# Start-up of the long-convolution stage: filter kernel built and stored in two channel halves, scratch buffers reordered, early loads and warm-up matmuls moved

A Trainium2 kernel in raw Bass, reviewed for correctness before it was run.

## The reference

~~~python
import numpy as np
import jax
import jax.numpy as jnp
def _softmax(x, axis=-1):
    return jax.nn.softmax(x, axis=axis)
def _gelu(x):
    return jax.nn.gelu(x, approximate=True)
def _silu(x):
    return jax.nn.silu(x)
def _sigmoid(x):
    return jax.nn.sigmoid(x)
def _layernorm(x, axis=-1, eps=1e-05):
    m = jnp.mean(x, axis=axis, keepdims=True)
    v = jnp.var(x, axis=axis, keepdims=True)
    return (x - m) / jnp.sqrt(v + eps)
def _scatter_add(tgt, idx, src, axis=0):
    return tgt.at[idx].add(src)
def _segment_sum(src, seg, n):
    return jax.ops.segment_sum(src, seg, n)
kernel_name = 'mk_cond_resid_d4_seqx_r8_130fcc'
def setup_inputs(seed: int=0):
    np.random.seed(seed)
    _w = jnp.asarray
    def _rec_inputs():
        import jax
        import jax.numpy as jnp
        _rk = jax.random.key(seed)
        x = -0.0003929 + 0.9999 * jax.random.normal(jax.random.fold_in(_rk, 1), (128, 32, 512), jnp.float32)
        _lenS = 32 - jax.random.randint(jax.random.fold_in(_rk, 7), (128,), 0, max(1, 32 // 4) + 1, jnp.int32)
        _lenS2 = 32 - jax.random.randint(jax.random.fold_in(_rk, 8), (128,), 0, max(1, 32 // 4) + 1, jnp.int32)
        itok_B_78_3631 = jax.random.randint(jax.random.fold_in(_rk, 11), (128,), 78, 454, jnp.int32)
        itok_B_0_15 = jax.random.randint(jax.random.fold_in(_rk, 12), (128,), 0, 16, jnp.int32)
        itok_B_2_6 = jax.random.randint(jax.random.fold_in(_rk, 13), (128,), 2, 7, jnp.int32)
        return (x, itok_B_78_3631, itok_B_0_15, itok_B_2_6)
    x, itok_B_78_3631, itok_B_0_15, itok_B_2_6 = _rec_inputs()
    def _L0_cond_setup():
        import math
        import jax, jax.numpy as jnp
        import numpy as np
        B, H, N, L = (16, 32, 64, 512)
        DT_MIN, DT_MAX = (0.001, 0.1)
        def _get_kernel(log_dt, C, log_A_real, A_imag, length):
            dt = jnp.exp(log_dt)
            Cc = C[..., 0] + 1j * C[..., 1]
            A = -jnp.exp(log_A_real) + 1j * A_imag
            dtA = A * dt[:, None]
            Ct = Cc * (jnp.exp(dtA) - 1.0) / A
            P = dtA[:, :, None] * jnp.arange(length, dtype=jnp.float32)
            K = 2.0 * jnp.einsum('hn,hnl->hl', Ct, jnp.exp(P)).real
            return K
        key = jax.random.key(seed)
        ks = jax.random.split(key, 5)
        u = jax.random.normal(ks[0], (B, H, L), dtype=jnp.float32)
        log_dt = jax.random.uniform(ks[1], (H,), dtype=jnp.float32) * (math.log(DT_MAX) - math.log(DT_MIN)) + math.log(DT_MIN)
        C = jax.random.normal(ks[2], (H, N, 2), dtype=jnp.float32)
        log_A_real = jnp.log(0.5 * jnp.ones((H, N), dtype=jnp.float32))
        A_imag = math.pi * jnp.broadcast_to(jnp.arange(N, dtype=jnp.float32), (H, N))
        D = jax.random.normal(ks[3], (H,), dtype=jnp.float32)
        length = jax.random.randint(ks[4], (B,), 1, L + 1, dtype=jnp.int32)
        return {'u': u, 'log_dt': log_dt, 'C': C, 'log_A_real': log_A_real, 'A_imag': A_imag, 'D': D, 'length': length}
    _L0_cond_all = _L0_cond_setup()
    _L0_cond_in = {k: v for k, v in _L0_cond_all.items() if k in ('log_dt', 'C', 'log_A_real', 'A_imag', 'D')}
    del _L0_cond_all
    def _L1_cond_setup():
        import jax, jax.numpy as jnp
        import numpy as np
        B, C, T = (64, 32, 512)
        S, D = (16, 32)
        key = jax.random.key(seed)
        k1, k2, k3 = jax.random.split(key, 3)
        x = jax.random.normal(k1, (B, C, T), dtype=jnp.float32)
        condition = jax.random.randint(k2, (B,), 0, S, dtype=jnp.int64)
        bound = float(np.sqrt(6.0 / C))
        weights = jax.random.uniform(k3, (S, C, D), dtype=jnp.float32, minval=-bound, maxval=bound)
        return {'x': x, 'condition': condition, 'weights': weights}
    _L1_cond_all = _L1_cond_setup()
    _L1_cond_in = {k: v for k, v in _L1_cond_all.items() if k in ('weights',)}
    del _L1_cond_all
    def _L2_cond_setup():
        import jax, jax.numpy as jnp
        import numpy as np
        NUM_CONDITIONS = 16
        IN_CH = 32
        OUT_CH = 32
        B = 64
        T = 512
        key = jax.random.key(seed)
        k_x, k_w, k_c = jax.random.split(key, 3)
        x = jax.random.normal(k_x, (B, IN_CH, T), dtype=jnp.float32)
        bound = float(np.sqrt(6.0 / IN_CH))
        weights = jax.random.uniform(k_w, (NUM_CONDITIONS, IN_CH, OUT_CH), dtype=jnp.float32, minval=-bound, maxval=bound)
        condition = jax.random.randint(k_c, (B,), 0, NUM_CONDITIONS, dtype=jnp.int64)
        return {'x': x, 'weights': weights, 'condition': condition}
    _L2_cond_all = _L2_cond_setup()
    _L2_cond_in = {k: v for k, v in _L2_cond_all.items() if k in ('weights',)}
    del _L2_cond_all
    def _L3_cond_setup():
        import jax, jax.numpy as jnp
        import numpy as np
        B, N, H, F = (4, 64, 512, 1376)
        L, R, RANK = (1, 16, 16)
        SCALE = 0.5
        key = jax.random.key(seed)
        ks = jax.random.split(key, 12)
        nrm = lambda k, shape, fan: jax.random.normal(k, shape, jnp.float32) * fan ** (-0.5)
        inp = {'x': jax.random.normal(ks[0], (B, N, H), jnp.float32), 'W_gate': nrm(ks[1], (F, H), H), 'W_up': nrm(ks[2], (F, H), H), 'W_down': nrm(ks[3], (H, F), F), 'A_gate': nrm(ks[4], (L, R, RANK, H), H), 'B_gate': nrm(ks[5], (L, R, F, RANK), RANK), 'A_up': nrm(ks[6], (L, R, RANK, H), H), 'B_up': nrm(ks[7], (L, R, F, RANK), RANK), 'A_down': nrm(ks[8], (L, R, RANK, F), F), 'B_down': nrm(ks[9], (L, R, H, RANK), RANK), 'lora_indices': jax.random.randint(ks[10], (B,), 0, R), 'layer_idx': 0}
        return inp
    _L3_cond_all = _L3_cond_setup()
    _L3_cond_in = {k: v for k, v in _L3_cond_all.items() if k in ('W_gate', 'W_up', 'W_down', 'A_gate', 'B_gate', 'A_up', 'B_up', 'A_down', 'B_down')}
    del _L3_cond_all
    return {'x': x, 'itok_B_78_3631': itok_B_78_3631, 'itok_B_0_15': itok_B_0_15, 'itok_B_2_6': itok_B_2_6, 'L0_cond_log_dt': _L0_cond_in['log_dt'], 'L0_cond_C': _L0_cond_in['C'], 'L0_cond_log_A_real': _L0_cond_in['log_A_real'], 'L0_cond_A_imag': _L0_cond_in['A_imag'], 'L0_cond_D': _L0_cond_in['D'], 'L1_cond_weights': _L1_cond_in['weights'], 'L2_cond_weights': _L2_cond_in['weights'], 'L3_cond_W_gate': _L3_cond_in['W_gate'], 'L3_cond_W_up': _L3_cond_in['W_up'], 'L3_cond_W_down': _L3_cond_in['W_down'], 'L3_cond_A_gate': _L3_cond_in['A_gate'], 'L3_cond_B_gate': _L3_cond_in['B_gate'], 'L3_cond_A_up': _L3_cond_in['A_up'], 'L3_cond_B_up': _L3_cond_in['B_up'], 'L3_cond_A_down': _L3_cond_in['A_down'], 'L3_cond_B_down': _L3_cond_in['B_down']}
def reference(x, itok_B_78_3631, itok_B_0_15, itok_B_2_6, L0_cond_log_dt, L0_cond_C, L0_cond_log_A_real, L0_cond_A_imag, L0_cond_D, L1_cond_weights, L2_cond_weights, L3_cond_W_gate, L3_cond_W_up, L3_cond_W_down, L3_cond_A_gate, L3_cond_B_gate, L3_cond_A_up, L3_cond_B_up, L3_cond_A_down, L3_cond_B_down):
    import jax
    import jax.numpy as jnp
    def _L0_cond_ref(u, log_dt, C, log_A_real, A_imag, D, length):
        import math
        import jax, jax.numpy as jnp
        import numpy as np
        B, H, N, L = (16, 32, 64, 512)
        DT_MIN, DT_MAX = (0.001, 0.1)
        def _get_kernel(log_dt, C, log_A_real, A_imag, length):
            dt = jnp.exp(log_dt)
            Cc = C[..., 0] + 1j * C[..., 1]
            A = -jnp.exp(log_A_real) + 1j * A_imag
            dtA = A * dt[:, None]
            Ct = Cc * (jnp.exp(dtA) - 1.0) / A
            P = dtA[:, :, None] * jnp.arange(length, dtype=jnp.float32)
            K = 2.0 * jnp.einsum('hn,hnl->hl', Ct, jnp.exp(P)).real
            return K
        Bq, Hq, Lq = u.shape
        K = _get_kernel(log_dt, C, log_A_real, A_imag, Lq)
        n = 2 * Lq
        kf = jnp.fft.rfft(K, n=n)
        uf = jnp.fft.rfft(u, n=n)
        y = jnp.fft.irfft(uf * kf[None], n=n)[..., :Lq]
        y = y + u * D[:, None]
        mask = (jnp.arange(Lq)[None, :] < length[:, None]).astype(u.dtype)
        return y * mask[:, None, :]
    def _L1_cond_ref(x, condition, weights):
        import jax, jax.numpy as jnp
        import numpy as np
        B, C, T = (64, 32, 512)
        S, D = (16, 32)
        W = weights[condition]
        return jnp.einsum('bct,bcd->bdt', x, W)
    def _L2_cond_ref(x, weights, condition):
        import jax, jax.numpy as jnp
        import numpy as np
        NUM_CONDITIONS = 16
        IN_CH = 32
        OUT_CH = 32
        B = 64
        T = 512
        W = weights[condition]
        return jnp.einsum('bct,bcd->bdt', x, W)
    def _L3_cond_ref(x, W_gate, W_up, W_down, A_gate, B_gate, A_up, B_up, A_down, B_down, lora_indices, layer_idx):
        import jax, jax.numpy as jnp
        import numpy as np
        B, N, H, F = (4, 64, 512, 1376)
        L, R, RANK = (1, 16, 16)
        SCALE = 0.5
        def lora_add(base, inp, A, B):
            Ab = A[layer_idx][lora_indices]
            Bb = B[layer_idx][lora_indices]
            t = jnp.einsum('bri,bni->bnr', Ab, inp)
            return base + jnp.einsum('bor,bnr->bno', Bb, t) * SCALE
        gate = lora_add(jnp.einsum('bnh,fh->bnf', x, W_gate), x, A_gate, B_gate)
        up = lora_add(jnp.einsum('bnh,fh->bnf', x, W_up), x, A_up, B_up)
        act = jax.nn.silu(gate) * up
        down = lora_add(jnp.einsum('bnf,hf->bnh', act, W_down), act, A_down, B_down)
        return down
    x = x + _L0_cond_ref(x, L0_cond_log_dt, L0_cond_C, L0_cond_log_A_real, L0_cond_A_imag, L0_cond_D, itok_B_78_3631)
    x = x + _L1_cond_ref(x, itok_B_0_15, L1_cond_weights)
    x = x + _L2_cond_ref(x, L2_cond_weights, itok_B_0_15)
    x = x + _L3_cond_ref(x, L3_cond_W_gate, L3_cond_W_up, L3_cond_W_down, L3_cond_A_gate, L3_cond_B_gate, L3_cond_A_up, L3_cond_B_up, L3_cond_A_down, L3_cond_B_down, itok_B_2_6, 0)
    return x
_drawn_inputs = setup_inputs
def setup_inputs(seed=0):
    import zlib
    import numpy as np
    out = dict(_drawn_inputs(seed))
    spreads = {'L0_cond_log_A_real': (-0.6931471824645996, 0.2)}
    factors = {}
    for name, (base, spread) in spreads.items():
        noise = np.random.default_rng([zlib.crc32(name.encode()), seed]).standard_normal(out[name].shape)
        drawn = base * np.exp(spread * noise) if base else spread * noise
        out[name] = jnp.asarray(drawn.astype(out[name].dtype))
    for name, factor in factors.items():
        out[name] = (out[name] * factor).astype(out[name].dtype)
    return out
~~~

## The kernel before

This version passed the check below.

Parts that the change does not touch are left out, as marked.

~~~python
import math
from contextlib import ExitStack
import concourse.bass as bass
from concourse import mybir
ALU = mybir.AluOpType
ACT = mybir.ActivationFunctionType
F32 = mybir.dt.float32
F32R = mybir.dt.float32r
I32 = mybir.dt.int32
SP, ACTE = mybir.EngineType.SP, mybir.EngineType.Activation
B, C, T = 128, 32, 512
NS = 64
NCOND = 16
F = 1376
NA, RANK = 16, 16
P = 128
KT = T // P
FT = -(-F // P)
FTAIL = F - (FT - 1) * P
FP = FT * P
UI, UN = 32, T // 32
GB = P // C
NG = 2
BB = NG * GB
TB = BB * C
NBLK = B // BB
WGU = 2 * KT * FP
TN = GB * C
NT = B // GB
PAIRS = ((8, 11), (0, 4), (4, 8))
FW = {q: min(b * P, F) - a * P for q, (a, b) in enumerate(PAIRS)}
NAG = 2 * GB * RANK
KW = 2 * F + NAG
OFF_U = F + NAG
NAD = GB * RANK
DW = NAD + T + NAD
DH = (NAD + T) // 2
WA, WAD, WB, WBD = RANK * 2 * KT, RANK * FT, FT * 2 * P, T
WDJ = ((0, 4), (4, 8), (8, 11))
NW = 2 * KT + len(WDJ)
ROUND = 12582912.0
PIC = 3.1415925
C1 = 6.28125
C2 = 2.0 * math.pi - C1
L1 = 0.693359375
L2 = math.log(2.0) - L1
K_ID, K_BLK = 0, 128
K_N = 384
K_T, K_PU, K_PV, K_S = 0, 512, 528, 560
K_PN = 568
NTP = 4
NUW = 6
NWE, NUE = 6, 10
NW_KF, NW_T, NW_MLP = 4, 40, 30
UCOLS, VCOLS = C * UN, C * UI
X_SB = UCOLS
X_SBH = UCOLS + C
X_V = UCOLS + 2 * C
X_COS = X_V + VCOLS
X_CB = X_COS + UCOLS
X_N = X_CB + C
def cond_resid_kernel(nc, xT, x, lens, idx, ssm, dskip, cst, cstp, w1t, w2, wall, ta, tad, tb, tbd, out):
    kpad = nc.dram_tensor("kpad", (C, P + T), F32, kind="Internal").ap()
    x1p = nc.dram_tensor("x1p", (B * C, T), F32, kind="Internal").ap()
    tm_d = nc.dram_tensor("tm_d", (NCOND, C, 2, C), F32, kind="Internal").ap()
    x1p_bct = x1p.rearrange("(b c) t -> b c t", c=C)
    ctx = ExitStack()
    with ctx:
        def sem(name):
            return ctx.enter_context(nc.semaphore(name))
        def sbin(stack):
            return lambda name, shape, dt=F32: stack.enter_context(nc.sbuf_tensor(name, shape, dt))
        ps = ctx.enter_context(nc.psum_tensor("ps", [P, 8, 512], F32))
        gub = [ps[:, n, :] for n in range(4)]
        atp = ps[:, 4, :]
        misc = ps[:, 5, :]
        acc = [ps[:, 6 + n, 0:DH] for n in range(2)]
        yp = [ps[:, n, :] for n in range(4)]
        kp = [ps[0:UN, 6 + n, :] for n in range(2)]
        wmp = ps[0:C, 5, :]
        def split_buffers(name, shape):
# ... lines 82 to 94 left out
        with ExitStack() as early:
            ua = sbin(early)("ua", [P, NUW, 2, KT * B])
        wd_hi = sbin(ctx)("wd_hi", [P, FT, DW], F32R)
        with ExitStack() as early:
            ub = sbin(early)("ub", [P, NUW, 2, KT * B])
        with ExitStack() as raw_only:
            wd_raw = sbin(raw_only)("wd_raw", [P, FT, DW])
# ... lines 102 to 105 left out
        sb = sbin(prep)
        wms = sb("wms", [C, NCOND, 2, C])
        w1s = sb("w1s", [C, NCOND, C])
        w2s = sb("w2s", [C, NCOND, C])
        prep.close()
        sb = sbin(ctx)
        brs = [sb("braw0", [P, 4 * 2 * P])]
        bdraw = sb("bdraw", [P, T])
        mask = sb("mask", [P, GB * RANK])
        agraw = sb("agraw", [P, GB * WA])
        adraw = sb("adraw", [P, GB * WAD])
        x1_hi, xa, x1_lo = split_buffers("x1", [P, T])
        x1s = [x1_hi, x1_lo]
        xb = sb("xb", [P, T])
        prep = ExitStack()
        sb = sbin(prep)
        csp = sb("csp", [P, K_PN])
        pk = sb("pk", [P, 5, C])
        dsk = sb("dsk", [1, C])
        xs = sb("xs", [P, X_N])
        kk = sb("kk", [P, X_N])
        ex = sb("ex", [P, C, UN + UI])
        sm = sb("sm", [P, 24, C])
        two_k = sb("two_k", [P, 2, C], I32)
        zer = sb("zer", [C, P])
        kf = sb("kf", [UN, C, UI])
        prep.close()
        conv = ExitStack()
        sb = sbin(conv)
        tr = sb("tr", [P, NTP, 2, T])
        yo = sb("yo", [P, 2, 2, T])
        ux = sb("ux", [P, C // 2 - 2 * NUW, 2, KT * B])
        conv.close()
        sb = sbin(ctx)
        brs.append(sb("braw1", [P, 4 * 2 * P]))
        bst = sb("bst", [P, 2, 4 * 2 * P], F32R)
        bdst = sb("bdst", [P, T], F32R)
        x3n = sb("x3n", [P, 2, T])
        x3s = [sb("x3_hi", [P, KT, TN], F32R), sb("x3_lo", [P, KT, TN], F32R)]
        act_t = sb("act_t", [P, T])
        ats = [sb("at_hi", [P, T], F32R), sb("at_lo", [P, T], F32R)]
        tm = sb("tm", [P, 2, P])
        ts2 = [sb("t_hi", [P, 2, P], F32R), sb("t_lo", [P, 2, P], F32R)]
        tdm = sb("tdm", [P, P])
        tds = [sb("td_hi", [P, P], F32R), sb("td_lo", [P, P], F32R)]
        outb = sb("outb", [P, T])
        names = """pk cst cstp small lens w12 zer kf kout wm wms tst tt0 tt1 tt2 tt3 x0
            a1 da dch ph tg kuv kps whi wlo wlv y
            ev yst0 yst1 wz msk
            xin xsum x1hi x1lo wbd x3mm x3n x3t x3hi x3lo
            ag aghi aglo ad adhi adlo b0 b1 bhi blo bd bdhi bdlo
            bfree la tm tmt thi2 tlo2 gu silu mul att ahi alo td tdm tdt tdhi tdlo accd evac ost""".split() + [
            f"wl{n}" for n in range(NW)] + [f"u{q}" for q in range(C // 2)]
        s = {n: sem("s_" + n) for n in names}
        def at(eng, value):
            return value if isinstance(value, int) else eng.snap(value)
        ident = cs[:, K_ID:K_ID + P]
        tvals = csp[:, K_T:K_T + T]
        def u_pair(q):
            return (ub[:, q] if q < NUW else ua[:, q - NUW] if q < 2 * NUW else ux[:, q - 2 * NUW])
        def load_toeplitz(eng, q):
            src = kpad[2 * q:2 * q + 2, 0:T]
            src = bass.AP(src.tensor, src.offset, [[1, P], [P + T, 2], [1, T]])
            eng.dma_start(tr[:, q % NTP], src).then_inc(s[f"tt{q % NTP}"], 16)
        def load_u(eng, q):
            eng.dma_start(u_pair(q), xT[2 * q:2 * q + 2].rearrange("c p w -> p c w")).then_inc(s[f"u{q}"], 16)
        def entries(engine, i, which, count, lo, hi):
            row = ixs[0:1, bass.ds((i * 2 + which) * BB + lo, hi - lo)]
            _, values = nc.values_load_multi_w_load_instructions(row, engines=(engine,), min_val=0, max_val=count - 1)
            return [bass.ds(v, 1) for v in values]
        pu = csp[:, K_PU:K_PU + UN]
        pv = csp[:, K_PV:K_PV + UI]
        def outer(eng, dst, col, powers, n):
            return eng.tensor_tensor(dst.rearrange("p (h n) -> p h n", n=n),
# ... lines 180 to 214 left out
        def _(sp):
            sp.dma_start(pk[:], ssm).then_inc(s["pk"], 16)
            sp.dma_start(csp[:], cstp).then_inc(s["cstp"], 16)
            sp.dma_start(cs[:], cst[:, 0:P]).then_inc(s["cst"], 16)
            sp.dma_start(w1s[:], w1t).then_inc(s["w12"], 16)
            sp.dma_start(w2s[:], w2).then_inc(s["w12"], 16)
            sp.dma_start(dsk[:], dskip).then_inc(s["small"], 16)
            sp.dma_start(leni[:], lens).then_inc(s["lens"], 16)
            sp.dma_start(ixs[:], idx).then_inc(s["small"], 16)
            def load_w(n):
                sp.dma_start(w_part(wg_raw, wd_raw, n), w_hbm(n)).then_inc(s[f"wl{n}"], 16)
            for n in range(NWE):
                load_w(n)
                load_u(sp, n)
            for q in range(NWE, NUE):
                load_u(sp, q)
            sp.wait_ge(s["wms"], 2)
            sp.dma_start(tm_d.rearrange("s c l d -> c s l d"), wms[:]).then_inc(s["tst"], 16)
            def load_wbd(t, e, p):
                if t is not None:
                    sp.wait_ge(s["x3mm"], t)
                for b in range(GB):
                    p0, p1 = b * C, (b + 1) * C
                    sp.dma_start(wbd[p0:p1, p, :, p0:p1].bitcast(F32), tm_d[e[b]].rearrange("a c l d -> (a c) l d")
                                 ).then_inc(s["wbd"], 16)
            def load_x(t):
                row = at(sp, t * TN)
                sp.wait_ge(s["x3mm"], t)
                sp.dma_start(xa[:], x1p[bass.ds(row, TN), :]).then_inc(s["xin"], 16)
                sp.dma_start(xb[:], x[bass.ds(row, TN), :]).then_inc(s["xin"], 16)
# ... lines 245 to 250 left out
            def load_ad(t, e, first=False):
                if not first:
                    sp.wait_ge(s["adlo"], t)
                for b in range(GB):
                    sp.dma_start(adraw[:, b * WAD:(b + 1) * WAD], tad[e[b]].rearrange("a p w -> (a p) w")
                                 ).then_inc(s["ad"], 16)
            def load_b(t, e, p, q, free=None):
                if free is not None:
                    sp.wait_ge(s["blo"], free)
                    sp.sem_inc(s["bfree"], 1)
                o, w = PAIRS[q][0] * 2 * P, (PAIRS[q][1] - PAIRS[q][0]) * 2 * P
                for b in range(GB):
                    rows = tb[e[b], :, o:o + w].rearrange("a k w -> (a k) w")
                    sp.dma_start(brs[(p + q) % 2][b * 2 * RANK:(b + 1) * 2 * RANK, 0:w],
                                 rows.unsqueeze(1).to_broadcast([RANK, 2, w])).then_inc(s[f"b{(p + q) % 2}"], 16)
            def load_bd(t, e, first=False):
                if not first:
                    sp.wait_ge(s["bdlo"], t)
                for b in range(GB):
                    rows = tbd[e[b]].rearrange("a k w -> (a k) w")
                    sp.dma_start(bdraw[b * 2 * RANK:(b + 1) * 2 * RANK, :],
                                 rows.unsqueeze(1).to_broadcast([RANK, 2, T])).then_inc(s["bd"], 16)
            def store_out(t):
                row = at(sp, t * TN)
                sp.wait_ge(s["evac"], t + 1)
                sp.dma_start(out[bass.ds(row, TN), :], outb[:]).then_inc(s["ost"], 16)
            def tile_io(t, p, here, there, mixes, first=False, last=False):
# ... lines 278 to 280 left out
                if not last:
                    load_ag(t + 1, there)
                    load_ad(t + 1, there)
                    load_wbd(t if not first else None, mixes, 1 - p)
                    load_b(t + 1, there, 1 - p, 0, t * 3 + 2)
                if not first:
# ... lines 287 to 290 left out
            def block_io(i, first=False, last=False):
                here = entries(SP, i, 0, NA, 0, BB)
                there = None if last else entries(SP, i + 1, 0, NA, 0, GB)
                mixes = entries(SP, i, 1, NCOND, GB, BB)
                after = None if last else entries(SP, i + 1, 1, NCOND, 0, GB)
                if first:
                    load_b(0, here[0:GB], 0, 1)
                tile_io(i * 2, 0, here[0:GB], here[GB:], mixes, first=first)
                tile_io(i * 2 + 1, 1, here[GB:], there, after, last=last)
            sp.wait_ge(s["kout"], 32)
            for q in range(NTP):
                load_toeplitz(sp, q)
            sp.wait_ge(s["small"], 32)
            sp.wait_ge(s["wz"], 1)
            sp.wait_ge(s["tst"], 16)
            here = entries(SP, 0, 0, NA, 0, GB)
            mixes = entries(SP, 0, 1, NCOND, 0, GB)
            def alongside(q):
                if q < 2 * KT - NWE:
                    load_w(NWE + q)
                if 1 <= q <= C // 2 - NUE:
                    load_u(sp, NUE + q - 1)
                if q == NUW - 1:
                    for n in range(2 * KT, NW):
                        load_w(n)
                if q == NUW + 1:
                    load_wbd(None, mixes, 0)
                    sp.dma_start(xb[:], x[0:TN, :]).then_inc(s["x0"], 16)
                if q == NUW + 2:
                    load_ag(0, here, True)
                if q == NUW + 3:
                    load_b(0, here, 0, 0)
                if q == NUW + 4:
                    load_ad(0, here, True)
                if q == NUW + 5:
                    load_bd(0, here, True)
            def to_tile(c):
                sp.dma_start(xa[c:P:C, :], yo[0:GB, c // 2 % 2, c % 2, :]).then_inc(s["x0"], 16)
            def store_y(q):
                sp.dma_start(x1p_bct[:, 2 * q:2 * q + 2, :], yo[:, q % 2]).then_inc(s[f"yst{q % 2}"], 16)
            for q in range(C // 2 - 2):
                sp.wait_ge(s["ev"], 2 * q + 2)
                store_y(q)
                if q + NTP < C // 2:
                    load_toeplitz(sp, q + NTP)
                alongside(q)
            sp.wait_ge(s["ev"], C - 2)
# ... lines 338 to 342 left out
            for b in range(GB):
                sp.dma_start(xa[b * C:b * C + C - 4, :], x1p[b * C:b * C + C - 4, :]).then_inc(s["x0"], 16)
            sp.wait_ge(s["ev"], C - 1)
            to_tile(C - 2)
            sp.wait_ge(s["ev"], C)
            to_tile(C - 1)
            store_y(C // 2 - 1)
            sp.wait_ge(s["x0"], 16 * (5 + GB))
            sp.wait_ge(s["yst0"], 16 * C // 4)
            sp.wait_ge(s["yst1"], 16 * C // 4)
            block_io(0, first=True)
            with sp.Fori(1, NBLK - 1) as i:
                block_io(i)
            block_io(NBLK - 1, last=True)
            store_out(NT - 1)
            sp.wait_ge(s["ost"], 16 * NT)
        @block.gpsimd
        def _(pool):
            nc.gpsimd.memset(zer[:], 0.0).then_inc(s["zer"], 1)
            nc.gpsimd.memset(wbd[:].bitcast(F32), 0.0).then_inc(s["wz"], 1)
            def w_low(n):
                pool.wait_ge(s["whi"], n + 1)
                nc.gpsimd.tensor_tensor(w_part(wg_lo, wd_lo, n), w_part(wg_raw, wd_raw, n),
                                        w_part(wg_hi, wd_hi, n).bitcast(F32), ALU.subtract).then_inc(s["wlo"], 1)
            pool.wait_ge(s["kf"], 1)
            for n in (0, 1, 2, 3, 4, 5, 8, 9, 10):
                w_low(n)
            sub = nc.gpsimd.tensor_tensor
            def x_sum(t):
                pool.wait_ge(s["xin"], t * 32)
                sub(xa[:], xa[:], xb[:], ALU.add).then_inc(s["xsum"], 1)
            def x1_low(t):
                pool.wait_ge(s["x1hi"], t + 1)
                sub(x1_lo[:], xa[:], x1_hi[:].bitcast(F32), ALU.subtract).then_inc(s["x1lo"], 1)
            def ag_low(t):
                pool.wait_ge(s["aghi"], t + 1)
                for u in range(2):
                    last = sub(ag_view(wg_lo, u), ag_from(u), ag_view(wg_hi, u).bitcast(F32), ALU.subtract)
                last.then_inc(s["aglo"], 1)
            def ad_low(t, p):
                pool.wait_ge(s["adhi"], t + 1)
                sub(ad_view(wd_lo, p), ad_from(), ad_view(wd_hi, p).bitcast(F32), ALU.subtract).then_inc(s["adlo"], 1)
            def b_low(t, p, q):
                pool.wait_ge(s["bhi"], t * 3 + q + 1)
                v = b_view(p, q)
                sub(v, b_from(p, q), v.bitcast(F32), ALU.subtract).then_inc(s["blo"], 1)
            def bd_low(t):
                pool.wait_ge(s["bdhi"], t + 1)
                sub(bdst[:], bdraw[:], bdst[:].bitcast(F32), ALU.subtract).then_inc(s["bdlo"], 1)
            ag_low(0)
            ad_low(0, 0)
# ... lines 394 to 412 left out
        def _(act):
            def w_high(chunks):
                for n in chunks:
                    act.wait_ge(s[f"wl{n}"], 16)
                    nc.scalar.activation(w_part(wg_hi, wd_hi, n), w_part(wg_raw, wd_raw, n), ACT.Copy
                                         ).then_inc(s["whi"], 1)
            act.wait_ge(s["zer"], 1)
            act.dma_start(kpad[:, 0:P - 1], zer[:, 0:P - 1]).then_inc(s["kout"], 16)
            act.wait_ge(s["da"], 1)
            nc.scalar.activation(sm[:, 4, :], sm[:, 2, :], ACT.Tanh, scale=0.5).then_inc(s["a1"], 1)
            act.wait_ge(s["cstp"], 16)
            for h in range(C):
                last = nc.scalar.activation(ex[:, h, :], csp[:, K_PU:K_PU + UN + UI], ACT.Exp, scale=sm[:, 2, h:h + 1])
            last.then_inc(s["a1"], 1)
            w_high((0,))
            act.wait_ge(s["ph"], 2)
            nc.scalar.activation(xs[:, X_COS:X_N], xs[:, X_COS:X_N], ACT.Sin, bias=csp[:, K_S + 4:K_S + 5], scale=-1.0)
            nc.scalar.activation(xs[:, 0:X_V], xs[:, 0:X_V], ACT.Sin).then_inc(s["tg"], 1)
            nc.scalar.activation(xs[:, X_V:X_COS], xs[:, X_V:X_COS], ACT.Sin, bias=csp[:, K_S + 3:K_S + 4]
                                 ).then_inc(s["tg"], 1)
            act.wait_ge(s["wm"], 1)
            wm3 = wmp.rearrange("c (s d) -> c s d", d=C)
            nc.scalar.activation(wms[:, :, 0, :].bitcast(F32R), wm3, ACT.Copy).then_inc(s["wms"], 1)
            w_high(range(1, NWE))
            act.wait_ge(s["kf"], 1)
            act.dma_start(kpad[:, P - 1:P - 1 + T].rearrange("h (i j) -> i h j", j=UI), kf[:]).then_inc(s["kout"], 16)
            w_high(range(NWE, 2 * KT))
            act.wait_ge(s["y"], 4 * NUW)
            w_high(range(8, NW))
            copy = nc.scalar.activation
            def x1_high(t):
                act.wait_ge(s["xsum"], t + 1)
                copy(x1_hi[:], xa[:], ACT.Copy).then_inc(s["x1hi"], 1)
            def x3_copy(t, p):
                act.wait_ge(s["x3mm"], t + 1)
                copy(x3n[:, p, :], misc, ACT.Copy).then_inc(s["x3n"], 1)
            def x3_high(t):
                act.wait_ge(s["x3t"], t + 1)
                copy(x3s[0][:].rearrange("p k n -> p (k n)"), misc, ACT.Copy).then_inc(s["x3hi"], 1)
            def ag_high(t, first=False):
                act.wait_ge(s["ag"], (t + 1) * 16 * GB)
# ... lines 454 to 457 left out
                last.then_inc(s["aghi"], 1)
            def ad_high(t, p, free=None):
                act.wait_ge(s["ad"], (t + 1) * 16 * GB)
                if free is not None:
                    act.wait_ge(s["td"], free)
                copy(ad_view(wd_hi, p), ad_from(), ACT.Copy).then_inc(s["adhi"], 1)
            def b_high(t, p, q, free=None):
                slot = (p + q) % 2
                act.wait_ge(s[f"b{slot}"], (t * 3 + q - slot) * 8 * GB + 16 * GB)
# ... lines 467 to 474 left out
            def silu(t, p, q):
                w = FW[q]
                act.wait_ge(s["gu"], t * 3 + q + 1)
                copy(act_t[:, 0:w], gub[2 * ((p + q) % 2)][:, 0:w], ACT.Silu).then_inc(s["silu"], 1)
            def a_high(t, q, to=None):
                n = PAIRS[q][1] - PAIRS[q][0]
                act.wait_ge(s["att"], t * 3 + q + 1)
                copy((ats[0] if to is None else to)[:, 0:n * P], atp[:, 0:n * P], ACT.Copy).then_inc(s["ahi"], 1)
            def t_high(t):
                act.wait_ge(s["tmt"], t + 1)
                copy(ts2[0][:].rearrange("p u n -> p (u n)"), misc[:, 0:2 * P], ACT.Copy).then_inc(s["thi2"], 1)
            def td_high(t):
                act.wait_ge(s["tdt"], t + 1)
                copy(tds[0][:], misc[:, 0:P], ACT.Copy).then_inc(s["tdhi"], 1)
            ag_high(0, True)
            ad_high(0, 0)
# ... lines 491 to 531 left out
        def _(dve):
            chain = [0]
            def link(ins):
                chain[0] += 1
                ins.then_inc(s["dch"], 1)
                dve.wait_ge(s["dch"], chain[0])
            V = nc.vector
            def w_low(n):
                dve.wait_ge(s["whi"], n + 1)
                V.tensor_tensor(w_part(wg_lo, wd_lo, n), w_part(wg_raw, wd_raw, n),
                                w_part(wg_hi, wd_hi, n).bitcast(F32), ALU.subtract).then_inc(s["wlv"], 1)
            def v(n):
                return sm[:, n, :]
            DT, EA, A_, BI, TH = 0, 1, 2, 3, 4
            aim, cr, ci = pk[:, 2, :], pk[:, 3, :], pk[:, 4, :]
            dve.wait_ge(s["pk"], 16)
            ek, er, eq, e0 = sm[:, 5:7, :], sm[:, 7:9, :], sm[:, 9:11, :], sm[:, 11:13, :]
            link(V.tensor_scalar(e0, pk[:, 0:2, :], 87.0, -87.0, ALU.min, ALU.max))
# ... lines 550 to 562 left out
            link(V.tensor_tensor(v(BI), aim, v(DT), ALU.mult))
            dve.wait_ge(s["cstp"], 16)
            outer(V, xs[:, 0:UCOLS], BI, pu, UN)
            outer(V, xs[:, X_V:X_COS], BI, pv, UI)
# ... lines 567 to 581 left out
            last.then_inc(s["ph"], 1)
            dve.wait_ge(s["ph"], 1)
            V.scalar_tensor_tensor(out=xs[:, X_COS:X_N], in0=xs[:, 0:UCOLS + C], scalar=-1.0, in1=xs[:, 0:UCOLS + C],
                                   op0=ALU.mult, op1=ALU.max).then_inc(s["ph"], 1)
            dve.wait_ge(s["lens"], 16)
            link(V.tensor_copy(lenf[:], leni[:]))
            link(V.tensor_scalar(mk[:], tvals, lenf[:, 0:1], None, ALU.is_lt))
            dve.wait_ge(s["a1"], 1)
            OM, RC, EM, A2, I2, ER, EI, GR, GI, TR_, TI = 5, 6, 7, 8, 9, 10, 11, 12, 13, 14, 15
            T1, T2, PP, QQ, XA, XB = 16, 17, 18, 19, 20, 22
# ... lines 592 to 597 left out
            link(V.tensor_scalar(v(OM), v(TH), -1.0, 1.0, ALU.mult, ALU.add))
            V.tensor_tensor(v(A2), v(A2), v(T1), ALU.add)
            link(V.reciprocal(v(RC), v(OM)))
            V.reciprocal(v(I2), v(A2))
            link(V.scalar_tensor_tensor(out=v(EM), in0=v(TH), scalar=2.0, in1=v(RC), op0=ALU.mult, op1=ALU.mult))
            dve.wait_ge(s["tg"], 1)
            sb_, cb, sbh = xs[:, X_SB:X_SB + C], xs[:, X_CB:X_CB + C], xs[:, X_SBH:X_SBH + C]
            V.tensor_tensor(v(T1), sbh, sbh, ALU.mult)
            V.scalar_tensor_tensor(out=v(EI), in0=v(EM), scalar=1.0, in1=sb_, op0=ALU.add, op1=ALU.mult)
            link(V.tensor_tensor(v(ER), v(EM), cb, ALU.mult))
            link(V.scalar_tensor_tensor(out=v(ER), in0=v(T1), scalar=-2.0, in1=v(ER), op0=ALU.mult, op1=ALU.add))
            V.tensor_tensor(pair(XA), pair(ER), twice(aim), ALU.mult)
            link(V.tensor_tensor(pair(XB), pair(ER), twice(v(EA)), ALU.mult))
            V.tensor_tensor(v(GR), v(XA + 1), v(XB), ALU.subtract)
            link(V.scalar_tensor_tensor(out=v(GI), in0=v(XB + 1), scalar=-1.0, in1=v(XA), op0=ALU.mult,
                                        op1=ALU.subtract))
            link(V.tensor_tensor(pair(GR), pair(GR), twice(v(I2)), ALU.mult))
            V.tensor_tensor(pair(XA), pair(GR), twice(cr), ALU.mult)
            link(V.tensor_tensor(pair(XB), pair(GR), twice(ci), ALU.mult))
            V.tensor_tensor(v(TR_), v(XA), v(XB + 1), ALU.subtract)
            link(V.tensor_tensor(v(TI), v(XA + 1), v(XB), ALU.add))
            sre, sim = csp[:, K_S:K_S + 1], csp[:, K_S + 1:K_S + 2]
            V.tensor_scalar(v(T1), v(TI), sim, None, ALU.mult)
            link(V.tensor_scalar(v(T2), v(TR_), sim, None, ALU.mult))
            V.scalar_tensor_tensor(out=v(PP), in0=v(TR_), scalar=sre, in1=v(T1), op0=ALU.mult, op1=ALU.subtract)
            link(V.scalar_tensor_tensor(out=v(QQ), in0=v(TI), scalar=sre, in1=v(T2), op0=ALU.mult, op1=ALU.add))
            dve.wait_ge(s["a1"], 2)
            dve.wait_ge(s["tg"], 2)
            V.tensor_tensor(xs[:, X_V:X_COS].rearrange("p (h n) -> p h n", n=UI),
                            xs[:, X_V:X_COS].rearrange("p (h n) -> p h n", n=UI), ex[:, :, UN:UN + UI], ALU.mult)
            us3 = kk[:, 0:UCOLS].rearrange("p (h n) -> p h n", n=UN)
            uc3 = kk[:, UCOLS:2 * UCOLS].rearrange("p (h n) -> p h n", n=UN)
            V.tensor_tensor(us3, xs[:, 0:UCOLS].rearrange("p (h n) -> p h n", n=UN),
                            v(QQ).unsqueeze(2).to_broadcast([P, C, UN]), ALU.mult)
            link(V.tensor_tensor(uc3, xs[:, X_COS:X_COS + UCOLS].rearrange("p (h n) -> p h n", n=UN),
                                 v(PP).unsqueeze(2).to_broadcast([P, C, UN]), ALU.mult))
            link(V.tensor_tensor(kk[:, 0:UCOLS], kk[:, UCOLS:2 * UCOLS], kk[:, 0:UCOLS], ALU.subtract))
            V.tensor_tensor(us3, us3, ex[:, :, 0:UN], ALU.mult).then_inc(s["kuv"], 1)
            dve.wait_ge(s["wms"], 1)
            V.tensor_tensor(wms[:, :, 1, :].bitcast(F32R), wmp.rearrange("c (s d) -> c s d", d=C),
                            wms[:, :, 0, :], ALU.subtract).then_inc(s["wms"], 1)
            for n in range(2):
                dve.wait_ge(s["kps"], n + 1)
                last = V.tensor_scalar(kf[:].rearrange("i h j -> i (h j)")[:, n * 512:(n + 1) * 512], kp[n], 2.0,
                                       None, ALU.mult)
            link(last)
            dve.wait_ge(s["small"], 32)
            d0 = kf[0:1, :, 0:1].rearrange("i h j -> i (h j)")
            V.tensor_tensor(d0, d0, dsk[:], ALU.add).then_inc(s["kf"], 1)
            link(V.tensor_scalar(atp[:, 2 * P:3 * P], ident, 0.0, None, ALU.mult))
            link(V.tensor_reduce(odd[:], ident.rearrange("p (n e) -> p n e", e=2)[:, :, 1:2], mybir.AxisListType.XY, ALU.add))
            link(V.tensor_reduce(mask4[:], ident.rearrange("p (b e) -> p b e", b=GB), mybir.AxisListType.X, ALU.add))
            V.tensor_scalar(mask[:].rearrange("p (b r) -> p b r", b=GB), mask4[:].unsqueeze(2).to_broadcast([P, GB, RANK]),
                            0.5, None, ALU.mult).then_inc(s["msk"], 1)
            dve.wait_ge(s["msk"], 1)
            for h in range(C):
                q = h // 2
                if h in (10, 12):
                    w_low(NWE + (h - 10) // 2)
                dve.wait_ge(s["y"], h + 1)
                if q >= 2:
                    dve.wait_ge(s[f"yst{q % 2}"], 16 * (q // 2))
                V.tensor_tensor(yo[:, q % 2, h % 2, :], yp[h % 4], mk[:], ALU.mult).then_inc(s["ev"], 1)
            tt = V.tensor_tensor
            def x3_low(t):
                dve.wait_ge(s["x3hi"], t + 1)
                tt(x3s[1][:].rearrange("p k n -> p (k n)"), misc, x3s[0][:].rearrange("p k n -> p (k n)").bitcast(F32),
                   ALU.subtract).then_inc(s["x3lo"], 1)
            def t_mask(t, p):
                dve.wait_ge(s["la"], t + 1)
                dup = [2, NAD, 2]
                tt(tm[:].rearrange("p u (n e) -> p u n e", e=2),
                   gub[2 * (p % 2)][:, FW[0]:FW[0] + NAG].rearrange("p (u n) -> p u n", u=2).unsqueeze(3).to_broadcast([P] + dup),
                   mask[:].unsqueeze(1).unsqueeze(3).to_broadcast([P] + dup), ALU.mult).then_inc(s["tm"], 1)
            def t_low(t):
                dve.wait_ge(s["thi2"], t + 1)
                tt(ts2[1][:].rearrange("p u n -> p (u n)"), misc[:, 0:2 * P],
                   ts2[0][:].rearrange("p u n -> p (u n)").bitcast(F32), ALU.subtract).then_inc(s["tlo2"], 1)
            def act_mul(t, p, q):
                w = FW[q]
                dve.wait_ge(s["silu"], t * 3 + q + 1)
                tt(act_t[:, 0:w], act_t[:, 0:w], gub[2 * ((p + q) % 2) + 1][:, 0:w], ALU.mult).then_inc(s["mul"], 1)
            def a_low(t, q, to=None):
                n = PAIRS[q][1] - PAIRS[q][0]
                hi, lo = to or ats
                dve.wait_ge(s["ahi"], t * 3 + q + 1)
                tt(lo[:, 0:n * P], atp[:, 0:n * P], hi[:, 0:n * P].bitcast(F32), ALU.subtract
                   ).then_inc(s["alo"], 1)
            def td_mask(t, p):
                dve.wait_ge(s["td"], t + 1)
                cols = acc[0][:, 0:NAD] if p == 0 else acc[1][:, DH - NAD:DH]
                dup = [NAD, 2]
                tt(tdm[:].rearrange("p (n e) -> p n e", e=2), cols.unsqueeze(2).to_broadcast([P] + dup),
                   mask[:].unsqueeze(2).to_broadcast([P] + dup), ALU.mult).then_inc(s["tdm"], 1)
            def td_low(t):
                dve.wait_ge(s["tdhi"], t + 1)
                tt(tds[1][:], misc[:, 0:P], tds[0][:].bitcast(F32), ALU.subtract).then_inc(s["tdlo"], 1)
            def out_sum(t, p, stored=None):
                dve.wait_ge(s["accd"], t + 1)
                if stored is not None:
                    dve.wait_ge(s["ost"], stored)
                cut = DH - NAD if p == 0 else DH
                left = acc[0][:, NAD:DH] if p == 0 else acc[0]
                right = acc[1] if p == 0 else acc[1][:, 0:DH - NAD]
                tt(outb[:, 0:cut], left, x3n[:, p, 0:cut], ALU.add)
                tt(outb[:, cut:T], right, x3n[:, p, cut:T], ALU.add).then_inc(s["evac"], 1)
            dve.wait_ge(s["x0"], 16 * (5 + GB))
            tt(xa[:], xa[:], xb[:], ALU.add).then_inc(s["xsum"], 1)
            dve.wait_ge(s["x1hi"], 1)
            tt(x1_lo[:], xa[:], x1_hi[:].bitcast(F32), ALU.subtract).then_inc(s["x1lo"], 1)
            x3_low(0)
            def tile_dve(t, p, first=False, second=False, last=False):
# ... lines 710 to 728 left out
            tile_dve(1, 1, second=True)
            with dve.Fori(1, NBLK - 1) as i:
                tile_dve(i * 2, 0)
                tile_dve(i * 2 + 1, 1)
# ... lines 733 to 740 left out
        def _(pe):
            mm = nc.tensor.matmul
            pe.wait_ge(s["w12"], 32)
            pe.wait_ge(s["cst"], 16)
            idc = cs[0:C, K_ID:K_ID + C]
            for c in range(NCOND):
                o = wmp[:, c * C:(c + 1) * C]
                mm(o, w1s[:, c, :], w2s[:, c, :], start=True, stop=False)
                mm(o, w1s[:, c, :], idc, start=False, stop=False)
                mm(o, idc, w2s[:, c, :], start=False, stop=False)
                last = mm(o, idc, idc, start=False, stop=True)
            last.then_inc(s["wm"], 1)
            pe.wait_ge(s["kuv"], 1)
            for h in range(C):
                n, o = h // (C // 2), h % (C // 2) * UI
                last = mm(kp[n][:, o:o + UI], kk[:, h * UN:(h + 1) * UN],
                          xs[:, X_V + h * UI:X_V + (h + 1) * UI], start=True, stop=True)
                if (h + 1) % (C // 2) == 0:
                    last.then_inc(s["kps"], 1)
            PASSES = ((0, 0), (0, 1), (1, 0))
            def keep_warm(bank, n):
                for _ in range(n):
                    mm(bank[:, 0:2 * P], wg_hi[:, 0, 0:P], wg_hi[:, 0, 0:2 * P], start=True, stop=True)
            pe.wait_ge(s["whi"], 1)
            pe.wait_ge(s["wms"], 2)
            keep_warm(misc, NW_KF)
            pe.wait_ge(s["kf"], 1)
            keep_warm(misc, NW_T)
            for h in range(C):
                q = h // 2
                if h % 2 == 0:
                    pe.wait_ge(s[f"u{q}"], 16)
                    pe.wait_ge(s[f"tt{q % NTP}"], 16 * (q // NTP) + 16)
                if h >= 4:
                    pe.wait_ge(s["ev"], h - 3)
                for c in range(KT):
                    last = mm(yp[h % 4][:, c * P:T], u_pair(q)[:, h % 2, c * P:(c + 1) * P],
                              tr[:, q % NTP, h % 2, 0:T - c * P], start=(c == 0), stop=(c == KT - 1))
                last.then_inc(s["y"], 1)
            wgs = [wg_hi, wg_lo]
            wds = [wd_hi, wd_lo]
            def mix(t, p):
                pe.wait_ge(s["x1hi"], t + 1)
                pe.wait_ge(s["wbd"], (t + 1) * 16 * GB)
                mm(misc, wbd[:, p, 0, :], x1_hi[:], start=True, stop=False)
                mm(misc, wbd[:, p, 1, :], x1_hi[:], start=False, stop=False)
                pe.wait_ge(s["x1lo"], t + 1)
                mm(misc, wbd[:, p, 0, :], x1_lo[:], start=False, stop=True).then_inc(s["x3mm"], 1)
            def x3_turn(t, p):
                pe.wait_ge(s["x3n"], t + 1)
                for k in range(KT):
                    last = nc.tensor.transpose(misc[:, k * P:(k + 1) * P], x3n[:, p, k * P:(k + 1) * P], ident)
                last.then_inc(s["x3t"], 1)
            def chunk(p, q, u):
# ... lines 795 to 818 left out
            def td_turn(t):
                pe.wait_ge(s["tdm"], t + 1)
                nc.tensor.transpose(misc[:, 0:P], tdm[:], ident).then_inc(s["tdt"], 1)
            def a_turn(t, q):
                pe.wait_ge(s["mul"], t * 3 + q + 1)
# ... lines 824 to 828 left out
                last.then_inc(s["att"], 1)
            def down(t, p, q, blocks=None):
                pe.wait_ge(s["alo"], t * 3 + q + 1)
                j0, j1 = PAIRS[q]
# ... lines 833 to 920 left out
def kernel(**inputs):
# ... lines 922 to 974 left out
    for name, a in arrays.items():
        a = np.ascontiguousarray(a)
        feeds["in_" + name] = a
        args.append(nc.dram_tensor("in_" + name, a.shape, mb.dt.from_np(a.dtype), kind="ExternalInput").ap())
    args.append(nc.dram_tensor("out_x", (B * C, T), mb.dt.from_np(np.dtype("float32")), kind="ExternalOutput").ap())
# ... lines 980 to 983 left out
~~~

## The change

The change shortens the time before the first convolution matmul. The SSM filter is now built, scaled and written to `kpad` in two halves of 16 channels, so the first four Toeplitz loads can start while the second half is still in progress. The scratch tensors are reordered so that the Toeplitz tiles cover only scratch that is finished by then. The mixing-weight low part, its store and several weight and input loads move out of the critical path, and the warm-up matmuls use bank 3 so that they need not wait for bank 5.

~~~diff
--- before.py
+++ after.py
@@ -50,9 +50,10 @@
 K_PN = 568
 NTP = 4
 NUW = 6
 NWE, NUE = 6, 10
-NW_KF, NW_T, NW_MLP = 4, 40, 30
+CH = C // 2
+NW_T, NW_MLP = 36, 30
 UCOLS, VCOLS = C * UN, C * UI
 X_SB = UCOLS
 X_SBH = UCOLS + C
 X_V = UCOLS + 2 * C
@@ -118,24 +119,24 @@
         x1s = [x1_hi, x1_lo]
         xb = sb("xb", [P, T])
         prep = ExitStack()
         sb = sbin(prep)
+        xs = sb("xs", [P, X_N])
+        kk = sb("kk", [P, X_N])
+        kf = sb("kf", [UN, C, UI])
+        dsk = sb("dsk", [1, C])
         csp = sb("csp", [P, K_PN])
         pk = sb("pk", [P, 5, C])
-        dsk = sb("dsk", [1, C])
-        xs = sb("xs", [P, X_N])
-        kk = sb("kk", [P, X_N])
         ex = sb("ex", [P, C, UN + UI])
         sm = sb("sm", [P, 24, C])
         two_k = sb("two_k", [P, 2, C], I32)
         zer = sb("zer", [C, P])
-        kf = sb("kf", [UN, C, UI])
         prep.close()
         conv = ExitStack()
         sb = sbin(conv)
+        ux = sb("ux", [P, C // 2 - 2 * NUW, 2, KT * B])
+        yo = sb("yo", [P, 2, 2, T])
         tr = sb("tr", [P, NTP, 2, T])
-        yo = sb("yo", [P, 2, 2, T])
-        ux = sb("ux", [P, C // 2 - 2 * NUW, 2, KT * B])
         conv.close()
         sb = sbin(ctx)
         brs.append(sb("braw1", [P, 4 * 2 * P]))
         bst = sb("bst", [P, 2, 4 * 2 * P], F32R)
@@ -148,9 +149,9 @@
         ts2 = [sb("t_hi", [P, 2, P], F32R), sb("t_lo", [P, 2, P], F32R)]
         tdm = sb("tdm", [P, P])
         tds = [sb("td_hi", [P, P], F32R), sb("td_lo", [P, P], F32R)]
         outb = sb("outb", [P, T])
-        names = """pk cst cstp small lens w12 zer kf kout wm wms tst tt0 tt1 tt2 tt3 x0
+        names = """pk cst cstp small lens w12 zer kf kout kout1 wm wms tst tt0 tt1 tt2 tt3 x0
             a1 da dch ph tg kuv kps whi wlo wlv y
             ev yst0 yst1 wz msk
             xin xsum x1hi x1lo wbd x3mm x3n x3t x3hi x3lo
             ag aghi aglo ad adhi adlo b0 b1 bhi blo bd bdhi bdlo
@@ -227,10 +228,11 @@
                 load_w(n)
                 load_u(sp, n)
             for q in range(NWE, NUE):
                 load_u(sp, q)
-            sp.wait_ge(s["wms"], 2)
-            sp.dma_start(tm_d.rearrange("s c l d -> c s l d"), wms[:]).then_inc(s["tst"], 16)
+            def store_mixes():
+                sp.wait_ge(s["wms"], 2)
+                sp.dma_start(tm_d.rearrange("s c l d -> c s l d"), wms[:]).then_inc(s["tst"], 16)
             def load_wbd(t, e, p):
                 if t is not None:
                     sp.wait_ge(s["x3mm"], t)
                 for b in range(GB):
@@ -299,31 +301,34 @@
                 tile_io(i * 2 + 1, 1, here[GB:], there, after, last=last)
             sp.wait_ge(s["kout"], 32)
             for q in range(NTP):
                 load_toeplitz(sp, q)
+            for n in range(NWE, 2 * KT):
+                load_w(n)
+            for q in range(NUE, 2 * NUW):
+                load_u(sp, q)
+            sp.wait_ge(s["kout1"], 16)
+            store_mixes()
             sp.wait_ge(s["small"], 32)
             sp.wait_ge(s["wz"], 1)
             sp.wait_ge(s["tst"], 16)
             here = entries(SP, 0, 0, NA, 0, GB)
             mixes = entries(SP, 0, 1, NCOND, 0, GB)
             def alongside(q):
-                if q < 2 * KT - NWE:
-                    load_w(NWE + q)
-                if 1 <= q <= C // 2 - NUE:
-                    load_u(sp, NUE + q - 1)
+                if q < C // 2 - 2 * NUW:
+                    load_u(sp, 2 * NUW + q)
                 if q == NUW - 1:
-                    for n in range(2 * KT, NW):
-                        load_w(n)
-                if q == NUW + 1:
                     load_wbd(None, mixes, 0)
                     sp.dma_start(xb[:], x[0:TN, :]).then_inc(s["x0"], 16)
-                if q == NUW + 2:
+                if 0 <= q - NUW < NW - 2 * KT:
+                    load_w(2 * KT + q - NUW)
+                if q == NUW + 3:
                     load_ag(0, here, True)
-                if q == NUW + 3:
+                if q == NUW + 4:
                     load_b(0, here, 0, 0)
-                if q == NUW + 4:
+                if q == NUW + 5:
                     load_ad(0, here, True)
-                if q == NUW + 5:
+                if q == NUW + 6:
                     load_bd(0, here, True)
             def to_tile(c):
                 sp.dma_start(xa[c:P:C, :], yo[0:GB, c // 2 % 2, c % 2, :]).then_inc(s["x0"], 16)
             def store_y(q):
@@ -363,9 +368,9 @@
             def w_low(n):
                 pool.wait_ge(s["whi"], n + 1)
                 nc.gpsimd.tensor_tensor(w_part(wg_lo, wd_lo, n), w_part(wg_raw, wd_raw, n),
                                         w_part(wg_hi, wd_hi, n).bitcast(F32), ALU.subtract).then_inc(s["wlo"], 1)
-            pool.wait_ge(s["kf"], 1)
+            pool.wait_ge(s["kf"], 2)
             for n in (0, 1, 2, 3, 4, 5, 8, 9, 10):
                 w_low(n)
             sub = nc.gpsimd.tensor_tensor
             def x_sum(t):
@@ -433,10 +438,13 @@
             act.wait_ge(s["wm"], 1)
             wm3 = wmp.rearrange("c (s d) -> c s d", d=C)
             nc.scalar.activation(wms[:, :, 0, :].bitcast(F32R), wm3, ACT.Copy).then_inc(s["wms"], 1)
             w_high(range(1, NWE))
-            act.wait_ge(s["kf"], 1)
-            act.dma_start(kpad[:, P - 1:P - 1 + T].rearrange("h (i j) -> i h j", j=UI), kf[:]).then_inc(s["kout"], 16)
+            for n in range(2):
+                hs = slice(n * CH, (n + 1) * CH)
+                act.wait_ge(s["kf"], n + 1)
+                act.dma_start(kpad[hs, P - 1:P - 1 + T].rearrange("h (i j) -> i h j", j=UI), kf[:, hs, :]
+                              ).then_inc(s["kout1" if n else "kout"], 16)
             w_high(range(NWE, 2 * KT))
             act.wait_ge(s["y"], 4 * NUW)
             w_high(range(8, NW))
             copy = nc.scalar.activation
@@ -622,35 +630,39 @@
             V.scalar_tensor_tensor(out=v(PP), in0=v(TR_), scalar=sre, in1=v(T1), op0=ALU.mult, op1=ALU.subtract)
             link(V.scalar_tensor_tensor(out=v(QQ), in0=v(TI), scalar=sre, in1=v(T2), op0=ALU.mult, op1=ALU.add))
             dve.wait_ge(s["a1"], 2)
             dve.wait_ge(s["tg"], 2)
-            V.tensor_tensor(xs[:, X_V:X_COS].rearrange("p (h n) -> p h n", n=UI),
-                            xs[:, X_V:X_COS].rearrange("p (h n) -> p h n", n=UI), ex[:, :, UN:UN + UI], ALU.mult)
-            us3 = kk[:, 0:UCOLS].rearrange("p (h n) -> p h n", n=UN)
-            uc3 = kk[:, UCOLS:2 * UCOLS].rearrange("p (h n) -> p h n", n=UN)
-            V.tensor_tensor(us3, xs[:, 0:UCOLS].rearrange("p (h n) -> p h n", n=UN),
-                            v(QQ).unsqueeze(2).to_broadcast([P, C, UN]), ALU.mult)
-            link(V.tensor_tensor(uc3, xs[:, X_COS:X_COS + UCOLS].rearrange("p (h n) -> p h n", n=UN),
-                                 v(PP).unsqueeze(2).to_broadcast([P, C, UN]), ALU.mult))
-            link(V.tensor_tensor(kk[:, 0:UCOLS], kk[:, UCOLS:2 * UCOLS], kk[:, 0:UCOLS], ALU.subtract))
-            V.tensor_tensor(us3, us3, ex[:, :, 0:UN], ALU.mult).then_inc(s["kuv"], 1)
+            for n in range(2):
+                hs = slice(n * CH, (n + 1) * CH)
+                u0 = slice(n * CH * UN, (n + 1) * CH * UN)
+                u1 = slice(UCOLS + n * CH * UN, UCOLS + (n + 1) * CH * UN)
+                v0 = xs[:, X_V + n * CH * UI:X_V + (n + 1) * CH * UI].rearrange("p (h n) -> p h n", n=UI)
+                c0 = xs[:, X_COS + n * CH * UN:X_COS + (n + 1) * CH * UN].rearrange("p (h n) -> p h n", n=UN)
+                us3 = kk[:, u0].rearrange("p (h n) -> p h n", n=UN)
+                uc3 = kk[:, u1].rearrange("p (h n) -> p h n", n=UN)
+                V.tensor_tensor(v0, v0, ex[:, hs, UN:UN + UI], ALU.mult)
+                V.tensor_tensor(us3, xs[:, u0].rearrange("p (h n) -> p h n", n=UN),
+                                v(QQ)[:, hs].unsqueeze(2).to_broadcast([P, CH, UN]), ALU.mult)
+                link(V.tensor_tensor(uc3, c0, v(PP)[:, hs].unsqueeze(2).to_broadcast([P, CH, UN]), ALU.mult))
+                link(V.tensor_tensor(kk[:, u0], kk[:, u1], kk[:, u0], ALU.subtract))
+                V.tensor_tensor(us3, us3, ex[:, hs, 0:UN], ALU.mult).then_inc(s["kuv"], 1)
+            dve.wait_ge(s["small"], 32)
+            for n in range(2):
+                hs = slice(n * CH, (n + 1) * CH)
+                dve.wait_ge(s["kps"], n + 1)
+                link(V.tensor_scalar(kf[:, hs, :].rearrange("i h j -> i (h j)"), kp[n], 2.0, None, ALU.mult))
+                d0 = kf[0:1, hs, 0:1].rearrange("i h j -> i (h j)")
+                V.tensor_tensor(d0, d0, dsk[:, hs], ALU.add).then_inc(s["kf"], 1)
             dve.wait_ge(s["wms"], 1)
             V.tensor_tensor(wms[:, :, 1, :].bitcast(F32R), wmp.rearrange("c (s d) -> c s d", d=C),
                             wms[:, :, 0, :], ALU.subtract).then_inc(s["wms"], 1)
-            for n in range(2):
-                dve.wait_ge(s["kps"], n + 1)
-                last = V.tensor_scalar(kf[:].rearrange("i h j -> i (h j)")[:, n * 512:(n + 1) * 512], kp[n], 2.0,
-                                       None, ALU.mult)
-            link(last)
-            dve.wait_ge(s["small"], 32)
-            d0 = kf[0:1, :, 0:1].rearrange("i h j -> i (h j)")
-            V.tensor_tensor(d0, d0, dsk[:], ALU.add).then_inc(s["kf"], 1)
             link(V.tensor_scalar(atp[:, 2 * P:3 * P], ident, 0.0, None, ALU.mult))
             link(V.tensor_reduce(odd[:], ident.rearrange("p (n e) -> p n e", e=2)[:, :, 1:2], mybir.AxisListType.XY, ALU.add))
             link(V.tensor_reduce(mask4[:], ident.rearrange("p (b e) -> p b e", b=GB), mybir.AxisListType.X, ALU.add))
             V.tensor_scalar(mask[:].rearrange("p (b r) -> p b r", b=GB), mask4[:].unsqueeze(2).to_broadcast([P, GB, RANK]),
                             0.5, None, ALU.mult).then_inc(s["msk"], 1)
             dve.wait_ge(s["msk"], 1)
+            dve.wait_ge(s["kout1"], 16)
             for h in range(C):
                 q = h // 2
                 if h in (10, 12):
                     w_low(NWE + (h - 10) // 2)
@@ -749,10 +761,11 @@
                 mm(o, w1s[:, c, :], idc, start=False, stop=False)
                 mm(o, idc, w2s[:, c, :], start=False, stop=False)
                 last = mm(o, idc, idc, start=False, stop=True)
             last.then_inc(s["wm"], 1)
-            pe.wait_ge(s["kuv"], 1)
             for h in range(C):
+                if h % CH == 0:
+                    pe.wait_ge(s["kuv"], h // CH + 1)
                 n, o = h // (C // 2), h % (C // 2) * UI
                 last = mm(kp[n][:, o:o + UI], kk[:, h * UN:(h + 1) * UN],
                           xs[:, X_V + h * UI:X_V + (h + 1) * UI], start=True, stop=True)
                 if (h + 1) % (C // 2) == 0:
@@ -761,12 +774,9 @@
             def keep_warm(bank, n):
                 for _ in range(n):
                     mm(bank[:, 0:2 * P], wg_hi[:, 0, 0:P], wg_hi[:, 0, 0:2 * P], start=True, stop=True)
             pe.wait_ge(s["whi"], 1)
-            pe.wait_ge(s["wms"], 2)
-            keep_warm(misc, NW_KF)
-            pe.wait_ge(s["kf"], 1)
-            keep_warm(misc, NW_T)
+            keep_warm(yp[3], NW_T)
             for h in range(C):
                 q = h // 2
                 if h % 2 == 0:
                     pe.wait_ge(s[f"u{q}"], 16)
~~~

## The check

The check is the build for the chip, then a run in the instruction-level simulator with its race detector on. The run must end, and the outputs must be finite and agree with the reference within bounds. The ways it can end:

A. it passes
B. a data race: two accesses to the same memory (SBUF, PSUM or DRAM) that nothing orders, a PSUM bank conflict among them
C. a semaphore race: a wait that different increments can meet, or an increment or clear that is not ordered with a wait and can change what the wait sees
D. deadlock or hang: instructions wait on each other for ever, whether the build finds the cycle, the simulator stops, or the run times out
E. NaN or inf turns up in an output or on the way
F. wrong values: finite, but they differ from the reference by more than the check allows
G. a read of memory that was never written or still holds another tile's data, or an access out of bounds
H. the build refuses the kernel: no space, an operand or instruction that the hardware rules do not allow, or a check of the builder such as low-precision accumulation
I. the chip stops the program with an error

## The review, before the run

**Scratch overlay, the riskiest part.** Offsets are in fp32 columns from the shared base.
- Prep: `xs` 0–2144, `kk` –4288, `kf` –5312, `dsk` –5344, `csp` –5912, `pk` –6072, `ex` –7608, `sm` –8376, `two_k` –8440, `zer` –8568.
- Conv: `ux` 0–4096, `yo` –6144, `tr` –10240.

**`tr` over `ex`, `sm`, `two_k`, `zer`.** The first four `load_toeplitz` calls run after `sp.wait_ge(s["kout"], 32)`, which needs only the `zer` store and the first-half store, so `kf` ≥ 1.
- DVE runs both `kuv` passes before the `kf` loop. The second-half reads of `ex`, `v(QQ)` and `v(PP)` therefore precede the first `kf` increment in DVE order.
- The file already relies on in-order completion within an engine: `last.then_inc(s["a1"], 1)` covers 32 activations.
- ACT's uses of `ex` and `sm` are ordered by `a1` ≥ 2 on DVE. The `zer` read is counted in the 32.

**`yo` over `kf`, `dsk`, `csp`, `pk`, tail of `kk`, head of `ex`.** DVE waits for `kout1` before the first `yo` write, which covers the second store. The first store is covered through `y` ≥ 1, then `tt0`, then `kout` 32. ACT's `csp` reads are behind `tg` and `a1`.

**`ux` over `xs` and `kk`.** `load_u(12..15)` is issued after SP passes `kout1`. That implies `kf` 2, `kps` 2 and so the last PE read.

**Later tensors over conv.** `braw1`, `bst`, `bdst` and half of `x3n` used to lie on `tr` and now lie on `ux`.
- `bst[:,0]` was on `tr` slot 1, last read at q=13. It is now on `ux[1]`, which is also q=13.
- The swap matches slot for slot and half for half, so unseen `y` waits that were sufficient before remain so. The `ats`…`outb` group matches in the other direction.

**Half splitting.** `kuv`, `kps` and `kf` each reach 2, and the waits use n+1.
- First-half `kk` columns are 0–256 and 512–768; second-half columns are 256–512 and 768–1024. The `X_V` halves are disjoint too.
- PE can read half 0 while DVE writes half 1.
- `kp[0]` is bank 6 and `kp[1]` is bank 7, so DVE reads one bank while PE fills the other.
- The read-after-write pairs keep `link`, including `kf` before `d0`.

**`kpad`.** Rows 0–15 come from the first store. The first four Toeplitz loads read rows 0–7, while rows 16–31 are written concurrently. Loads for q ≥ 4 follow the `kout1` wait. A separate semaphore means the second store cannot help meet `kout` ≥ 32.

**PSUM.** `keep_warm(yp[3], NW_T)` writes bank 3, which no engine reads before h=3. That channel restarts it with a full-width `start=True`. Bank 5 is next written after PE has waited for `ev`, which follows DVE's `wmp` read in DVE order. The dropped `wms` wait is therefore covered.

**Loads.**
- u: 0–9 early, 10–11 after the Toeplitz loads, 12–15 in `alongside(0..3)`. All 16 are issued once.
- w: 0–5, 6–7, then 8–10 at q=6..8. Parts 8–10 overwrite `ub` only after `ev` ≥ 14, while `ub` is finished at 12.
- `load_bd` lands at q=12, inside `range(14)`.
- The `x0` total is still 9 transfers. The earlier `load_wbd` still follows `wz` and `tst`.
- Reuse of `wms` by `braw0` follows `tst`.

**Deadlock.** ACT's stores need `kf`, then `kps`, then `kuv`, none of which needs SP beyond unconditional early loads. `wl6` and `wl7` are issued after `kout` only. DVE's `kout1` wait comes after both `kf` increments and the `wms` increment. No cycle was found.

**Shapes and numerics.** Slices are [P,16,32], [P,16,16] and [1,16], with the same arithmetic as before. The allocation total is unchanged.

**Least trusted place:** `tr` being loaded over `ex` and `sm` on the strength of `kf` ≥ 1 alone. DVE program order closes it.

Chances: A 88%, B 6%, C 1%, D 1.5%, E 0.5%, F 1%, G 1%, H 1%, I 0%.

Forecast: A

## The result

The version passed the check. It also gave the right result on a Trainium2 chip.

## Which parts matter

Each of these was run through the same check:

- the change without its part at lines 231 to 303 (from `sp.wait_ge(s["wms"], 2)`) of the kernel before: deadlocked ("DeadlockException: Deadlock detected! / simulate(): machine quiescent with 47 timeline(s) still parked — deadlock: /   core 0 I-1752: parked on SemWait { wait: SyncWait { sync_type: semaphore, id: 125, ant_name: Some("s_whi"), wait_mode: sem_ge_imm, wait_value: Some(9), wait_reg: None }, receive_overhead_ns: 35 }")
- the change without its part at lines 309 to 438 (from `if q < 2 * KT - NWE:`) of the kernel before: failed with a data race ("RaceCondition: Single-core race (core 0) / WRITE(kf) without proper synchronization with prior op READ(kf) that updates s_kout to 32, but this WRITE only waited on s_kout >= 0. The prior op is SDMA packets on HWDGE queue of Activation (qActDynamicHW) engines 0,1,2,3,4,5,6,7,8,9,10,11,12,13,14,15 (#1 on engine 0). / Prior Instruction I-1925 : ACT DMACopy wait:S[s_kf]>=1 out=[dt.float32@kpad_set+127:[[32, 16], [640, 32], [1, 32]]] in=[dt.float32@kf_set:[[1024, 16], [32, 32], [1, 32]]] queue=qActDynamicHW mode=Copy oob_is_err=True cce_op=AluOpType.bypass si")
- the change without its part at lines 626 to 646 (from `V.tensor_tensor(xs[:, X_V:X_COS].rearrange("p (h n) -> p h n", n=UI),`) of the kernel before: deadlocked ("DeadlockException: Deadlock detected! / simulate(): machine quiescent with 41 timeline(s) still parked — deadlock: /   core 0 I-1744: parked on SemWait { wait: SyncWait { sync_type: semaphore, id: 107, ant_name: Some("s_kf"), wait_mode: sem_ge_imm, wait_value: Some(2), wait_reg: None }, receive_overhead_ns: 8 }")

## Why

**The two halves of `kf`.** DVE writes the second half of `kf` while ACT's first store may still be reading.
- The new loop stores `kf[:, hs, :]` after `act.wait_ge(s["kf"], n + 1)`. The first store therefore reads channels 0–15 only, while DVE writes channels 16–31.
- The second run decides this place. With the old store left in, ACT read all 32 channels (`[32, 32]` in the tool's access pattern) after only `S[s_kf]>=1`, and the detector reported DVE's write to `kf` against that read.

**The producer side must split too.** With the old DVE block kept, the printed code gives `kuv` one increment.
- PE finishes its first 16 channels, then waits for `kuv` 2, so `kps` stays at 1.
- DVE, later in its own stream, waits for `kps` 2 before its only `kf` increment. No instruction supplies the second `kuv`.
- The third run stopped with a waiter parked on `s_kf` at 2. In the printed code that value matches `pool.wait_ge(s["kf"], 2)`; ACT would already be held at its first `kf` wait.

**The loads moved, not dropped.** Weight parts 6 and 7 and inputs 10 and 11 left `alongside` and now follow the first Toeplitz loads.
- Without the SP part nobody issues them. ACT waits on `wl6`, `whi` ends at 6, and Pool's `w_low(8)` needs 9.
- This fits the printed wait on `s_whi` at 9 in the first run. It is a missing producer, not a cycle.
- In the full version inputs 0–9, 10–11 and 12–15, and weight parts 0–5, 6–7 and 8–10, are each issued once. The last moved load, `load_bd` at `NUW + 6` = 12, is inside `range(C // 2 - 2)`, which ends at 13.

**Toeplitz tiles over scratch.** By the printed sizes `tr` starts at column 6144 of the region and covers most of `ex`, and `sm`, `two_k` and `zer`.
- SP loads it after `sp.wait_ge(s["kout"], 32)`, which needs `kf` 1 and not `kf` 2.
- It holds because the two DVE loops are separate: both `kuv` passes precede the first `kf` increment.
- Merging the loops would break it. The second half of `ex` lies at 6840–7608, under `tr` slots 0 and 1, and `PP` and `QQ` lie at 8184–8248, mostly under slot 2. Not run.

**Output and input tiles over `xs`, `kk`, `kf`.** `dve.wait_ge(s["kout1"], 16)` stands before the first `yo` write. SP passes the same count before `load_u` of pairs 12–15 into `ux`. That count needs `kf` 2, hence `kps` 2, hence PE's last read of `xs` and `kk`. Neither wait was left out alone; the first run lacked SP's, together with the moved loads.

**Separate store semaphores.** `kout` ends at exactly 32, from the zero store and the first half. Had the second store used it as well, 32 could be met by a mix of partial completions. The Trainium skill's page "DMA: Bandwidth & Descriptors" describes that effect for two DMAs in flight on one semaphore. Not run here.

**PSUM.** Each half of the filter fills one bank (16 × 32 = 512 columns), so DVE reads bank 6 while PE fills bank 7. `keep_warm(yp[3], NW_T)` writes bank 3. Had it stayed on `misc`, bank 5, with the `wms` wait removed, it could have met DVE's later read of `wmp`. Not run.

**Not settled.** The scratch reorder, the warm-up bank and each `kout1` wait were never tried separately. Their ordering rests on code reading and on the pass of the whole version. Nothing shown measures whether the start-up became shorter.

## On a chip

The result states that the version also gave the right answer on a Trainium2 chip. One point of timing to check for the chip: the Trainium skill's page "VectorE: DVE Perf Modes" says a Vector read straight after a Vector write, with no semaphore, can be stale on the chip. The new Vector code puts `link` between such dependent pairs, so this rests on that page and on the code.

## The review in hindsight

The forecast was right. The deciding step was refusing to accept `kout` 32 at face value: "DVE runs both `kuv` passes before the `kf` loop", which closes the overlay of `tr` on `ex` and `sm`, the place it named as least trusted.

Its count "`kuv`, `kps` and `kf` each reach 2" is the count whose failure the third run shows. Its list of loads, "All 16 are issued once", is the matter of the first run.

The second run raced on `kf` between the store and DVE's second half. The review covered `kf` mainly as an overlay of `yo`. Under half splitting it showed disjoint columns for `kk` and `X_V` but did not say that the first store's slice `kf[:, hs, :]` is what keeps it clear of DVE's next write. That is a small gap in the argument and does not touch the verdict.

## What to carry to other kernels

When one producer step is split in halves, check every consumer's slice and not only its count: a store of the whole buffer after the first half's signal races with the second half, as the second run showed. Check also that each raised wait has its added increment, and that each load removed from one place is issued in another; the runs with those parts missing deadlocked. Give two DMAs in flight separate semaphores when a waiter needs only one of them.
